# A change to a kernel

A Trainium2 kernel in raw Bass. Each change is traced through the code before it is run; then its result is given, and at the end why.

## The inputs

From the reference program:

~~~python
kernel_name = 'mk_gnn_resnorm_d4_gnn_r8_10d1a4'
~~~

The reference program's inputs, by name, type and shape:

~~~text
x: float32 [1250, 512]
src: int32 [21250]
dst: int32 [21250]
edge_attr_512: float32 [21250, 512]
L0_gnn_W1: float32 [512, 512]
L0_gnn_b1: float32 [512]
L0_gnn_W2: float32 [512, 512]
L0_gnn_b2: float32 [512]
L1_gnn_W1: float32 [512, 256]
L1_gnn_b1: float32 [256]
L1_gnn_W2: float32 [256, 512]
L1_gnn_b2: float32 [512]
L2_gnn_W: float32 [512, 512]
L2_gnn_b: float32 [512]
L3_gnn_W1: float32 [512, 512]
L3_gnn_b1: float32 [512]
L3_gnn_W2: float32 [512, 512]
L3_gnn_b2: float32 [512]
L3_gnn_gamma: float32 [512]
L3_gnn_beta: float32 [512]
~~~

## The kernel

This version passes the check below. Parts that the changes do not touch are left out, as marked.

~~~python
from contextlib import ExitStack
import concourse.bass as bass
from concourse import mybir
F32 = mybir.dt.float32
F32R = mybir.dt.float32r
BF16 = mybir.dt.bfloat16
F16 = mybir.dt.float16
I32 = mybir.dt.int32
ALU = mybir.AluOpType
ACT = mybir.ActivationFunctionType
AX = mybir.AxisListType
P = 128
N = 1250
D = 512
DH = 256
E = 21250
KC = D // P
NT = (N + P - 1) // P
TAIL = N - (NT - 1) * P
TPG = 4
GE = P * TPG
NG = (E + GE - 1) // GE
LAST = E - (NG - 1) * GE
LAST_P, LAST_R = divmod(LAST - P * 2, 2)
W = 38
NCODE = NT * W
CH = 418
CS = CH - 2
NCH = 3
CUTS = [(0, CH), (CH, 2 * CS + 2), (2 * CS + 2, N)]
BLOCK_SPAN = 7
BE = 256
NB = GE // BE
EW = 32
RING = 9
RING_C = 3
HOTS = 4
XRING = 3
ROWS_A = 32
Z_POOL, Z_DVE, Z_ACT = 2, 4, 8
FLAG_AT = 33
ACT_LOS = (2, 1, 2, 1)
NPAIR = NG // 2
LATE = 9
TURN_X = (18, 23)
GROUP_CUTS = (8, 16, 22, 28, 34, 38, NG)
GNODES, SLACK = 30, 24
NODE_CUTS = [0] + [GNODES * g - SLACK for g in GROUP_CUTS[:-1]] + [N]
NCUT = len(NODE_CUTS) - 1
SOON = 16
CMAX = max(b - a for a, b in zip(NODE_CUTS, NODE_CUTS[1:]))
XTILES = 4
TLAG = 3
BN_PARTS = ((0, 2 * P), (2 * P, 6 * P), (6 * P, N))
LN_SETS = ((0, 2), (2, 4), (4, 6), (6, 8), (8, 9), (9, 10))
PE_SUMS = (2, 3, 5, 6, 8, 9)
EPS = 1e-5
assert LAST_P == 1 and LAST_R == 0 and CS * (NCH - 1) + CH == N and NCODE <= 512 and NG == 2 + NT * HOTS and NG % 2 == 0 and NB * EW * 2 == P and not any(g % 2 for g in GROUP_CUTS)
assert BLOCK_SPAN * GE + 1 <= 4096 and BE < LAST < GE and (TPG * 2 + 3) * NG <= 512
def rows(j):
    return P if j < NT - 1 else TAIL
def gnn_kernel(nc, x, src, dst, edge_attr, w01, b01, w02, b02, w11, b11, w12, b12, w2, b2,
               w31, b31, w32, b32, gamma, beta, out, x3_dram):
    with ExitStack() as ctx:
        cursor = [(nc.sbuf_base + 31) // 32 * 32]
        def place(nbytes):
            at = cursor[0]
            cursor[0] += (nbytes + 31) // 32 * 32
            return at
        def at(name, shape, dtype, offset):
            return nc.alloc_sbuf_tensor_at(name, shape, dtype, offset=offset)
        def sb(name, shape, dtype):
            size = 2 if dtype in (BF16, F16) else 4
            n = 1
            for s in shape[1:]:
                n *= s
            return at(name, shape, dtype, place(n * size))
        def sem(name):
            return ctx.enter_context(nc.semaphore(name))
# ... lines 80 to 87 left out
        w2_s = sb("w2_s", [P, KC, D], F32)
        w01_s, w02_s = (at(n, [P, KC, D], F32, r_w + i * KC * D * 4) for i, n in enumerate(("w01_s", "w02_s")))
        w31_s, w32_s = (at(n, [P, KC, D], F32, r_w + i * KC * D * 4) for i, n in enumerate(("w31_s", "w32_s")))
        counts = at("counts", [P, NT, N], F32R, r_c)
        countsT = at("countsT", [P, NT, N], F32R, r_a)
        counts_x = at("counts_x", [P, NT, N], F32, r_c)
        countsT_x = at("countsT_x", [P, NT, N], F32, r_a)
        def f32(ap):
            return ap if ap.dtype == F32 else ap.bitcast(F32)
        def diagonal_of(c):
            main = c[:, :, :].rearrange("p j n -> p (j n)")[:, 0:(NT - 1) * (N + P)].rearrange("p (j r) -> p j r", r=N + P)[:, :, 0:P]
            return main, c[:, NT - 1, (NT - 1) * P:N]
        xT0 = at("xT0", [P, KC, N], F32, r_z)
        u_hi = at("u_hi", [P, NT, D], F32R, r_h)
# ... lines 102 to 148 left out
        def ea_slot(i):
            early = z2_lo_at // (TPG * D * 4)
            if early <= i < early + RING_C:
                return at(f"ea{i}", [P, TPG, D], F32, r_c + (XRING + i - early) * TPG * D * 4)
            return at(f"ea{i}", [P, TPG, D], F32, r_a + (i if i < early else i - RING_C) * TPG * D * 4)
# ... lines 154 to 162 left out
        cols = sb("cols", [P, 5, KC], F32)
# ... lines 164 to 169 left out
        hot_w = at("hot_w", [P, RING, TPG, EW], F32, w11_at)
        assert RING * TPG * EW <= 3 * D and w11_at + 4 * D * 4 <= w2_at
        zn = at("zn", [P, 2, D], F32, w2_at)
        h1 = at("h1", [P, KC, CMAX], F32, w2_at + 2 * D * 4)
        assert 2 * D + KC * CMAX <= KC * D
        base_i = sb("base_i", [1, 1 + NB, NG], I32)
# ... lines 176 to 190 left out
        degt = sb("degt", [P, 4, NT], F32)
        bn_st = sb("bn_st", [P, KC, NCUT, 6], F32)
        bn_mv = sb("bn_mv", [P, KC, 2], F32)
        bn_t = sb("bn_t", [P, 4, KC], F32)
        assert cursor[0] <= nc.sbuf_usable_end, cursor[0] - nc.sbuf_usable_end
        ps = ctx.enter_context(nc.psum_tensor("ps", [P, 8, 512], F32))
# ... lines 197 to 226 left out
        x3_copied = sem("x3_copied")
        pre_done, h1_ready, h2_done = sem("pre_done"), sem("h1_ready"), sem("h2_done")
        ea_loaded = [sem(f"ea_loaded{i}") for i in range(RING)]
        xg_loaded = [[sem(f"xg_loaded{i}_{r}") for r in range(TPG)] for i in range(XRING)]
# ... lines 231 to 237 left out
        w02_split, w2_split = sem("w02_split"), sem("w2_split")
        h1_hi0_ready, h1_f0_ready, z2_hi_ready = sem("h1_hi0_ready"), sem("h1_f0_ready"), sem("z2_hi_ready")
        h2_ready, bn_step, bn_sq, bn_ready = (
            sem("h2_ready"), sem("bn_step"), sem("bn_sq"), sem("bn_ready"))
        bn_calc, mv3_set = sem("bn_calc"), sem("mv3_set")
        std3_ready, rstd3_ready, nmr3_ready = sem("std3_ready"), sem("rstd3_ready"), sem("nmr3_ready")
        hn_dve, hn_act = sem("hn_dve"), sem("hn_act")
        def last_sum(j):
            return ps[0:rows(j), (j + 4) % 8, :] if j in PE_SUMS else xn[0:rows(j), j, :]
        out_stored = sem("out_stored")
        def node_rows(t):
            return t[0:(NT - 1) * P, :].rearrange("(j p) d -> p j d", p=P)
        def w_view(t):
            return t.rearrange("(k p) n -> p k n", p=P)
        def feature_cols(t):
            return t.rearrange("(c p) -> p c", p=P)
        def ea_rows(g):
            return edge_attr[g * GE:(g + 1) * GE, :].rearrange("(b p r) d -> p b (r d)", b=NB, r=2)
        def at_chunk(q):
            return GROUP_CUTS[q] + (1 if NCUT - 3 <= q < NCUT - 1 else 3)
        def pair_at(m):
            return 2 * m + (3 if m >= SOON else 4)
        def chunk_of(j):
            return (j * P + rows(j) - 1) // CS if j < NT - 1 else NCH - 1
        def act_lo(g):
            return range(TPG - ACT_LOS[g % HOTS], TPG)
        def tile_rows(g, r):
            return LAST_P if g == NG - 1 and r >= 2 else P
        def halves(i):
            return 2 * i, 2 * i + 1
        def chunk_ready(q):
            return 2 * GROUP_CUTS[q]
        def load_rows(queue, name, t):
            for a, b in ((0, ROWS_A), (ROWS_A, NG - 1)):
                queue.dma_start(row[name][a:b, :], t[a * GE:b * GE].rearrange("(g e) -> g e", e=GE)).then_inc(rows_loaded[name], 16)
            queue.dma_start(row[name][NG - 1:NG, 0:LAST], t[(NG - 1) * GE:E].rearrange("(a e) -> a e", a=1)).then_inc(rows_loaded[name], 16)
        block = ctx.enter_context(nc.Block())
        @block.sync
        def _(sp):
# ... lines 277 to 282 left out
            sp.dma_start(xn[0:TAIL, NT - 1, :], x[(NT - 1) * P:N, :]).then_inc(x_loaded[3], 16)
            sp.dma_start(cols[:, 0, :], feature_cols(b01), allow_slow_non_contiguous=True).then_inc(cols_loaded, 16)
            sp.dma_start(w02_s[:, :, :], w_view(w02)).then_inc(w02_loaded, 16)
            for t, b in ((b02_b, b02), (b11_b, b11), (b12_b, b12), (b2_b, b2)):
# ... lines 287 to 289 left out
            sp.dma_start(w2_s[:, :, :], w_view(w2)).then_inc(w2_loaded, 16)
            for i, b in enumerate((b31, b32, gamma, beta)):
                sp.dma_start(cols[:, 1 + i, :], feature_cols(b), allow_slow_non_contiguous=True).then_inc(cols_loaded, 16)
            sp.wait_ge(g_ready, NT)
            sp.dma_start(w31_s[:, :, :], w_view(w31)).then_inc(w3_loaded, 16)
            sp.dma_start(w32_s[:, :, :], w_view(w32)).then_inc(w3_loaded, 16)
            sp.wait_ge(agg_done[2], NCH * KC)
            def load(g):
                s = g % RING
                if g >= RING:
                    sp.wait_ge(scat_done, g - RING + 1)
                if g < NG - 1:
                    sp.dma_start(ea[s][:, :, :].rearrange("p (b r) d -> p b (r d)", b=NB), ea_rows(g)).then_inc(ea_loaded[s], 16)
                    return
                e0 = g * GE
                sp.dma_start(ea[s][:, 0:2, :].rearrange("p r d -> p (r d)"),
                             edge_attr[e0:e0 + BE, :].rearrange("(p r) d -> p (r d)", r=2)).then_inc(ea_loaded[s], 16)
                sp.dma_start(ea[s][0:LAST_P, 2:4, :].rearrange("p r d -> p (r d)"),
                             edge_attr[e0 + BE:e0 + BE + 2 * LAST_P, :].rearrange("(p r) d -> p (r d)", r=2)).then_inc(ea_loaded[s], 16)
# ... lines 309 to 342 left out
            def lo_hots(g):
                slot = g % HOTS
                if g >= HOTS:
                    pool.wait_ge(cnt_done, g - HOTS + 1)
                for r in range(act_lo(g)[0]):
                    ins = pool.tensor_scalar(hot_lo[:, slot, r, :], iota_n[:, 0:P], src_loT[:, r, g:g + 1], None, ALU.is_equal)
                ins.then_inc(lo_ready, 1)
# ... lines 350 to 376 left out
                def fix_load(g, r, attrs):
                    n = g * TPG + r
                    pool.tensor_copy(idx4[:, 0, 0:1], srcT_i[:, r:r + 1, bass.ds(g, 1)].rearrange("p a b -> p (a b)")).then_inc(fix_idx, 1)
                    pool.wait_ge(fix_idx, n + 1)
                    pool.sem_inc(idx_seen, 1)
                    pool.indirect_dma_start(out=xg[:, 0, 0, :], out_offset=None, in_=x3_dram[:, :],
                                            in_offset=bass.IndirectOffsetOnAxis(ap=idx4[:, 0, 0:1], axis=0)).then_inc(fix_x, 16)
                    pool.dma_start(xg[0:attrs.shape[0], 1, 0, :], attrs).then_inc(fix_e, 16)
                    pool.wait_ge(fix_added, n * KC + KC + 1)
# ... lines 386 to 393 left out
            def gather(g):
                slot = g % XRING
                for r in range(TPG if g < NG - 1 else 2):
                    if g >= XRING:
                        pool.wait_ge(add_done, TPG * (g - XRING) + r + 1)
                    pool.indirect_dma_start(out=xg[:, slot, r, :], out_offset=None, in_=x3_dram[:, :],
                                            in_offset=bass.IndirectOffsetOnAxis(ap=srcT_i[:, r, g:g + 1], axis=0)).then_inc(xg_loaded[slot][r], 16)
# ... lines 401 to 403 left out
        def _(act):
            def evac_T(n, j, dst_t):
                act.wait_ge(xT_done, n + 1)
                act.copy(dst_t[:, :, P * j:P * j + rows(j)],
                         ps[:, n % 2, :].rearrange("p (c n) -> p c n", c=KC)[:, :, 0:rows(j)]).then_inc(xT_evac, 1)
# ... lines 409 to 422 left out
            def act_hots(g):
                slot = g % HOTS
                if g >= HOTS:
                    act.wait_ge(cnt_done, g - HOTS + 1)
                for i, r in enumerate(act_lo(g)):
                    act.activation(hot_abs[:, slot, i, :], iota_n[:, 0:P], ACT.Abs, bias=src_loT[:, r, g:g + 1], scale=-1.0).then_inc(abs_ready, 1)
                for i, r in enumerate(act_lo(g)):
                    abs_made[0] += 1
                    act.wait_ge(abs_ready, abs_made[0])
                    ins = act.activation(hot_lo[:, slot, r, :], hot_abs[:, slot, i, :], ACT.Relu, bias=one_s[:, 0:1], scale=-1.0)
                ins.then_inc(act_lo_ready, 1)
            def evac_u(j):
                act.wait_ge(u_done, j + 1)
                act.copy(u_hi[0:rows(j), j, :], ps[0:rows(j), 2 + j % 2, :])
                act.copy(u_f[0:rows(j), j, :], ps[0:rows(j), 2 + j % 2, :]).then_inc(u_evac, 1)
# ... lines 438 to 448 left out
            def evac_agg(layer, nc_, emit):
                with act.Fori(0, NCH) as i:
                    for cc in range(nc_):
                        act.wait_ge(agg_done[layer], i * nc_ + cc + 1)
                        emit(cc, bass.ds(i * CS, CH))
# ... lines 454 to 456 left out
            act.wait_ge(cols_loaded, 80)
            evac_agg(0, KC, lambda cc, n: act.activation(h1_hi0[:, cc, n], ps[:, cc, 0:CH], ACT.Relu, bias=cols[:, 0, cc:cc + 1])
                     .then_inc(h1_hi0_ready, 1))
            act.wait_ge(w1_loaded, 32)
            act.copy(w11_hi[:, :, :], w11_s[:, :, :]).then_inc(w11_split, 1)
            def sqrt_var(n):
                act.wait_ge(ln_step, 2 * n + 2)
                act.activation(std[:, n % 2:n % 2 + 1], mv[:, n % 2, 1:2], ACT.Sqrt, bias=eps_s[:, 0:1]).then_inc(std_ready, 1)
            def copy_x1(j):
                act.wait_ge(xT_done, NT + j + 1)
                if j >= XTILES:
                    act.wait_ge(g_done, j - XTILES + 1)
                act.copy(x1_hi[:, j % XTILES, :, 0:rows(j)],
                         ps[:, 4 + j % 2, :].rearrange("p (c n) -> p c n", c=KC)[:, :, 0:rows(j)]).then_inc(x1_hi_ready, 1)
            def norm_and_turn(cT):
                for j in range(NT - 1):
                    sqrt_var(j)
                for t in range(3 * NT):
                    j, q = divmod(t, 3)
                    act.wait_ge(t_done, t + 1)
                    n0, n1 = 4 * P * q, min(4 * P * (q + 1), N)
                    act.copy(cT[0:rows(j), j, n0:n1], ps[0:rows(j), t % 4, 0:n1 - n0]).then_inc(t_evac, 1)
                    if t == 2:
                        sqrt_var(NT - 1)
                    if t in TURN_X:
                        copy_x1(TURN_X.index(t))
# ... lines 483 to 488 left out
            def relu_g(j):
                act.wait_ge(g_read, j + 1)
                act.activation(g_hi[0:rows(j), j, :], g_f[0:rows(j), j % 4, :], ACT.Relu)
                act.activation(g_f[0:rows(j), j % 4, :], g_f[0:rows(j), j % 4, :], ACT.Relu).then_inc(g_relu, 1)
            for j in range(len(TURN_X), NT):
                copy_x1(j)
# ... lines 495 to 504 left out
            def scale_x(j):
                act.wait_ge(x_ready, NT + j + 1)
                if j >= 2:
                    act.wait_ge(xs_ready, j - 1)
                if j == 0:
                    act.wait_ge(deg_ready, 1)
                act.activation(xs_f[0:rows(j), j % 2, :], xn[0:rows(j), j, :], ACT.Copy, scale=deg[0:rows(j), 1, j:j + 1])
                act.activation(xs_hi[0:rows(j), j, :], xn[0:rows(j), j, :], ACT.Copy, scale=deg[0:rows(j), 1, j:j + 1]).then_inc(xs_done, 1)
# ... lines 513 to 529 left out
            act.copy(hT[:, :, :], x3T[:, :, :]).then_inc(x3_copied, 1)
            def rectify(g):
                s = g % RING
                act.wait_ge(add_done, TPG * g + TPG)
                if g < NG - 1:
                    act.activation(ea[s][:, :, :], ea[s][:, :, :], ACT.Relu).then_inc(relu_done, 1)
                    return
                act.activation(ea[s][:, 0:2, :], ea[s][:, 0:2, :], ACT.Relu)
                act.activation(ea[s][0:LAST_P, 2:4, :], ea[s][0:LAST_P, 2:4, :], ACT.Relu).then_inc(relu_done, 1)
            def evac_pair(m):
                act.wait_ge(scat_done, 2 * m + 2)
                if m >= 2:
                    act.wait_ge(turn_done, m - 1)
                act.copy(zn[:, m % 2, :], ps[:, 4 + m % 2, :]).then_inc(zn_ready, 1)
            def hidden_chunk(q, f):
                n = NODE_CUTS[q + 1] - NODE_CUTS[q]
                act.wait_ge(pre_done, q * KC + f + 1)
                if q and f == 0:
                    act.wait_ge(h2_done, q * KC)
                act.activation(h1[:, f, 0:n], ps[:, 2 + f % 2, 0:n], ACT.Relu, bias=cols[:, 1, f:f + 1]).then_inc(h1_ready, 1)
            for g in range(NG + LATE):
                if g < NG:
                    rectify(g)
                if g % 2 == 0 and 2 <= g <= NG:
                    evac_pair(g // 2 - 1)
                for q in range(NCUT):
                    if g in (at_chunk(q) + 1, at_chunk(q) + 2):
                        for f in halves(g - at_chunk(q) - 1):
                            hidden_chunk(q, f)
            act.wait_ge(bn_step, 2 * KC)
            act.activation(bn_t[:, 0, :], bn_mv[:, :, 1:2].rearrange("p c a -> p (c a)"), ACT.Sqrt, bias=eps_s[:, 0:1]).then_inc(bn_sq, 1)
            act.wait_ge(bn_ready, 1)
            for n0, n1 in BN_PARTS:
                for cc in range(KC // 2, KC):
                    ins = act.activation(hT[:, cc, n0:n1], hT[:, cc, n0:n1], ACT.Identity, bias=bn_t[:, 3, cc:cc + 1], scale=bn_t[:, 2, cc:cc + 1])
                ins.then_inc(hn_act, 1)
            def normalise(i):
                act.wait_ge(nmr3_ready, i + 1)
                for j in range(*LN_SETS[i]):
                    act.activation(xn[0:rows(j), j, :], last_sum(j), ACT.Identity, bias=nmr3[0:rows(j), j:j + 1],
                                   scale=rstd3[0:rows(j), j:j + 1]).then_inc(x_ready, 1)
            for i, (a, b) in enumerate(LN_SETS):
                act.wait_ge(ln_step, 2 * (3 * NT + b))
                act.activation(std3[:, a:b], mv3[:, a:b, 1:2].rearrange("p j a -> p (j a)"), ACT.Sqrt, bias=eps_s[:, 0:1]).then_inc(std3_ready, 1)
                if i:
                    normalise(i - 1)
            normalise(len(LN_SETS) - 1)
        @block.vector
        def _(dve):
            steps = [0]
            def step(ins):
                steps[0] += 1
                ins.then_inc(prep, 1)
                dve.wait_ge(prep, steps[0])
            dve.memset(row["dst_i"][ROWS_A:NG, BE:GE], -1).then_inc(row_pad, 1)
            dve.memset(row["src_i"][ROWS_A:NG, BE:GE], 0).then_inc(row_pad, 1)
# ... lines 586 to 599 left out
            srcT = tabT[:, TPG:2 * TPG, :]
            step(dve.tensor_scalar(hiT_i[:, :, :], srcT_i[:, :, :], P.bit_length() - 1, None, ALU.logical_shift_right))
            dve.scalar_tensor_tensor(out=src_loT[:, :, :], in0=hiT_i[:, :, :], scalar=float(-P), in1=srcT,
                                     op0=ALU.mult, op1=ALU.add).then_inc(idx_ready, 1)
# ... lines 604 to 610 left out
            def counts_check(i):
                if i == 0:
                    dve.tensor_scalar(ltT[:, :, :], codeT[:, :, :], 1.0, None, ALU.is_ge).then_inc(checked, 1)
                if i == 1:
                    dve.wait_ge(checked, 1)
# ... lines 616 to 626 left out
                if i == 5:
                    dve.wait_ge(checked, 4)
                    dve.tensor_scalar(flag3[:, 2:3], flag3[:, 1:2], float(E), None, ALU.is_lt).then_inc(checked, 1)
                if i == 6:
                    dve.wait_ge(checked, 5)
# ... lines 632 to 636 left out
            def edge_windows():
                valid = valid_w[:, :, :]
                step(dve.tensor_tensor(relwT[:, :, :].rearrange("p (b r) g -> p b r g", b=NB), dstT.rearrange("p (b r) g -> p b r g", b=NB),
                                       base2_b.unsqueeze(2).to_broadcast([P, NB, 2, NG]), ALU.subtract))
                step(dve.tensor_scalar(valid, relwT[:, :, :], 0.0, None, ALU.is_ge))
                step(dve.scalar_tensor_tensor(out=valid, in0=relwT[:, :, :], scalar=float(EW), in1=valid, op0=ALU.is_lt, op1=ALU.mult))
                dve.tensor_reduce(bad_col[:, 1:2], valid.rearrange("p t g -> p (t g)"), AX.X, ALU.add).then_inc(bad_ready, 1)
            def order_check():
                lo_b, hi_b = (tabT[0:1, 2 * TPG + i, :] for i in (1, 2))
                cut1 = NG + NG - 1
                dve.tensor_tensor(gap[:, 0:NG], hi_b, lo_b, ALU.subtract)
                dve.tensor_tensor(gap[:, NG:cut1], lo_b[:, 1:NG], hi_b[:, 0:NG - 1], ALU.subtract)
                step(dve.tensor_tensor(gap[:, cut1:cut1 + NG // 2 - 1], lo_b[:, 2:NG:2],
                                       iota_n[0:1, 2 * GNODES - SLACK:GNODES * NG - SLACK:2 * GNODES], ALU.subtract))
                step(dve.tensor_reduce(flag3[:, 0:1], gap[:, :], AX.X, ALU.min))
            def join_flags():
                dve.wait_ge(bad_turned, 2)
                step(dve.tensor_reduce(flag3[:, 1:2], ps[0:1, 2, 0:P], AX.X, ALU.add))
                step(dve.tensor_scalar(flag3[:, 2:3], flag3[:, 1:2], float(E), None, ALU.is_lt))
                step(dve.scalar_tensor_tensor(out=flag3[:, 3:4], in0=flag3[:, 0:1], scalar=0.0, in1=flag3[:, 2:3],
                                              op0=ALU.is_lt, op1=ALU.max))
                dve.tensor_copy(flag_i[:, 1:2], flag3[:, 3:4]).then_inc(flag_ready, 1)
            dve.wait_ge(consts, 6)
            def code_hots(g):
                slot = g % HOTS
                if g >= HOTS:
                    dve.wait_ge(cnt_done, g - HOTS + 1)
                for r in range(TPG):
                    ins = dve.tensor_scalar(hot_code[:, slot, r, :], iota_c[:, :], codeT[:, r, g:g + 1], None, ALU.is_equal)
                ins.then_inc(hot_ready, 1)
            def add_counts(g):
                base = dve.value_load(base_i[0:1, 0, g:g + 1], min_val=0, max_val=N - W)
                if g + 2 < NG:
                    code_hots(g + 2)
                dve.wait_ge(cnt_done, g + 1)
                if g:
                    dve.wait_ge(cnt_added, g)
                win = counts[:, :, bass.ds(base, W)]
                dve.tensor_tensor(win, ps[:, 4 + g % HOTS, 0:NCODE].rearrange("p (h w) -> p h w", h=NT), f32(win), ALU.add).then_inc(cnt_added, 1)
            def low_u(j):
                dve.wait_ge(u_evac, j + 1)
                dve.tensor_tensor(u_lo[0:rows(j), j, :], u_f[0:rows(j), j, :], f32(u_hi[0:rows(j), j, :]),
                                  ALU.subtract).then_inc(u_ready, 1)
# ... lines 680 to 690 left out
            def diagonal(c, op, done):
                for d, i in zip(diagonal_of(c), (ident[:, :].unsqueeze(1).to_broadcast([P, NT - 1, P]), ident[:, 0:TAIL])):
                    dve.tensor_tensor(d, f32(d), i, op).then_inc(done, 1)
            def low_h0(c):
                for n in range(NCH * KC):
                    i, cc = divmod(n, KC)
                    nodes = slice(i * CS, i * CS + CH)
                    dve.wait_ge(h1_hi0_ready, n + 1)
                    dve.tensor_scalar(h1_f0[:, n % 2, :], ps[:, cc, 0:CH], cols[:, 0, cc:cc + 1], 0.0, ALU.add, ALU.max).then_inc(h1_f0_ready, 1)
                    dve.wait_ge(h1_f0_ready, n + 1)
                    dve.tensor_tensor(h1_lo0[:, cc, nodes], h1_f0[:, n % 2, :], h1_hi0[:, cc, nodes].bitcast(F32),
# ... lines 702 to 706 left out
            def in_degrees(c, cT):
                dve.tensor_reduce(deg[:, 2, 0:NT - 1], f32(cT[:, 0:NT - 1, :]), AX.X, ALU.add).then_inc(deg_step, 1)
                dve.tensor_reduce(deg[0:TAIL, 2, NT - 1:NT], f32(cT[0:TAIL, NT - 1, :]), AX.X, ALU.add).then_inc(deg_step, 1)
                diagonal(c, ALU.subtract, diag_taken)
# ... lines 711 to 714 left out
            with dve.If(irregular > 0):
# ... lines 716 to 718 left out
                with dve.Fori(0, TPG * NG) as t:
                    dve.tensor_scalar(fixc_dst[:, :], iota_n[:, :], ends[:, bass.ds(t, 1)], None, ALU.is_equal)
                    for h in range(NT):
                        dve.tensor_scalar(fixc_src[:, 0:rows(h)], iota_n[:, P * h:P * h + rows(h)],
                                          ends[:, bass.ds(t + TPG * NG, 1)], None, ALU.is_equal).then_inc(fixc_hot, 1)
                        dve.wait_ge(fixc_done, t * NT + h + 1)
                        for q, (n0, n1) in enumerate(CUTS):
# ... lines 726 to 736 left out
            def ln_begin(n, j, y_sum):
                dve.wait_ge(y_done, n + 1)
                y_sum(xn[0:rows(j), j, :], ps[0:rows(j), 4 + n % 2, :]).then_inc(y_read, 1)
                dve.wait_ge(y_read, n + 1)
                dve.bn_stats(stats[0:rows(j), n % 2, :], xn[0:rows(j), j, :]).then_inc(ln_step, 1)
                dve.wait_ge(ln_step, 2 * n + 1)
                dve.bn_aggr(mv[0:P if j < NT - 1 else TAIL, n % 2, :], stats[0:rows(j), n % 2, :]).then_inc(ln_step, 1)
            def ln_finish(n, j):
                dve.wait_ge(std_ready, n + 1)
                dve.reciprocal(rstd[0:rows(j), n % 2:n % 2 + 1], std[0:rows(j), n % 2:n % 2 + 1]).then_inc(rstd_ready, 1)
                dve.wait_ge(rstd_ready, n + 1)
                dve.tensor_scalar(xn[0:rows(j), j, :], xn[0:rows(j), j, :], mv[0:rows(j), n % 2, 0:1], rstd[0:rows(j), n % 2:n % 2 + 1],
                                  ALU.subtract, ALU.mult).then_inc(x_ready, 1)
            def layer_norm(layer, before, y_sum):
                for j in range(NT):
                    before(j)
                    ln_begin(NT * layer + j, j, y_sum(j))
                    if j:
                        ln_finish(NT * layer + j - 1, j - 1)
                ln_finish(NT * layer + NT - 1, NT - 1)
            def plus_x(j):
                return lambda xr, y: dve.tensor_tensor(xr, y, xr, ALU.add)
            layer_norm(0, lambda j: dve.wait_ge(xb_ready[0], j + 1), plus_x)
            edge_windows()
            order_check()
            def hidden_in(j):
                dve.wait_ge(x1_hi_ready, j + 1)
                dve.tensor_tensor(x1_lo[:, j % XTILES, :, 0:rows(j)], ps[:, 4 + j % 2, :].rearrange("p (c n) -> p c n", c=KC)[:, :, 0:rows(j)],
                                  x1_hi[:, j % XTILES, :, 0:rows(j)].bitcast(F32), ALU.subtract).then_inc(xT_evac, 1)
            def hidden_out(j):
                dve.wait_ge(g_done, j + 1)
                if j >= 4:
                    dve.wait_ge(g_ready, j - 3)
                dve.tensor_tensor(g_f[0:rows(j), j % 4, :], ps[0:rows(j), 6 + j % 2, 0:DH], b11_b[0:rows(j), :], ALU.add).then_inc(g_read, 1)
                dve.wait_ge(xT_done, NT + j + 1)
                dve.scalar_tensor_tensor(out=xn[0:rows(j), j, :], in0=b12_b[0:rows(j), :], scalar=deg[0:rows(j), 0, j:j + 1],
                                         in1=xn[0:rows(j), j, :], op0=ALU.mult, op1=ALU.add).then_inc(xb_ready[1], 1)
# ... lines 774 to 806 left out
            with dve.If(irregular > 0):
                with dve.Fori(0, NG) as g:
                    for rr in range(TPG):
                        n = g * TPG + rr
                        if rr == 0:
                            dve.wait_ge(fix_x, g * (16 * TPG) + 16)
                            dve.wait_ge(fix_e, g * (16 * TPG) + 16)
                        else:
                            dve.wait_ge(fix_x, g * (16 * TPG) + 16 * (rr + 1))
                            dve.wait_ge(fix_e, g * (16 * TPG) + 16 * (rr + 1))
                        dve.tensor_tensor(xg[:, 0, 0, :], xg[:, 0, 0, :], xg[:, 1, 0, :], ALU.add).then_inc(fix_msg, 1)
                        dve.wait_ge(fix_msg, n * 2 + 1)
                        dve.tensor_scalar(xg[:, 0, 0, :], xg[:, 0, 0, :], 0.0, None, ALU.max)
                        dve.tensor_scalar(fix_hot[:, :], iota_n[:, :],
                                          tabT[:, rr:rr + 1, bass.ds(g, 1)].rearrange("p a b -> p (a b)"), None,
                                          ALU.is_equal).then_inc(fix_msg, 1)
                        for cc in range(KC):
                            dve.wait_ge(fix_done, n * KC + cc + 1)
                            for q, (n0, n1) in enumerate(CUTS):
                                ins = dve.tensor_tensor(x3T[:, cc, n0:n1], ps[:, q, 0:n1 - n0], x3T[:, cc, n0:n1], ALU.add)
                            ins.then_inc(fix_added, 1)
                            dve.wait_ge(fix_added, n * KC + cc + 2)
                dve.memset(base_i[:, 1:1 + NB, :], N - EW).then_inc(win_cleared, 1)
                dve.memset(relwT[:, :, :], -1.0).then_inc(win_cleared, 1)
                dve.wait_ge(win_cleared, 2)
            dve.memset(mv3[:, :, :], 1.0).then_inc(mv3_set, 1)
            def add_rows(g):
                s, slot = g % RING, g % XRING
                dve.wait_ge(ea_loaded[s], 16 * (g // RING + 1) + 16 * (g == NG - 1))
                for r in range(TPG):
                    if g == NG - 1 and r >= 2:
                        dve.wait_ge(end_loaded[r - 2], 16)
                    else:
                        dve.wait_ge(xg_loaded[slot][r], 16 * (g // XRING + 1))
                    n = tile_rows(g, r)
                    dve.tensor_tensor(ea[s][0:n, r, :], ea[s][0:n, r, :], xg[0:n, slot, r, :], ALU.add).then_inc(add_done, 1)
                if g >= RING:
                    dve.wait_ge(scat_done, g - RING + 1)
                dve.tensor_tensor(hot_w[:, s, :, :], iota_n[:, 0:EW].unsqueeze(1).to_broadcast([P, TPG, EW]),
                                  relwT[:, :, g:g + 1].to_broadcast([P, TPG, EW]), ALU.is_equal).then_inc(win_ready, 1)
            def add_pair(m):
                bases = [dve.value_load(base_i[0:1, 1 + j % NB, 2 * m + j // NB:2 * m + j // NB + 1], min_val=0, max_val=N - EW)
                         for j in range(4)]
                dve.wait_ge(turn_done, m + 1)
                for j in range(4):
                    if m or j:
                        dve.wait_ge(win_added, 4 * m + j)
                    win = x3T[:, :, bass.ds(bases[j], EW)]
                    dve.tensor_tensor(win, win, ps[:, 6 + m % 2, :].rearrange("p (c w) -> p c w", c=KC)[:, :, EW * j:EW * j + EW],
                                      ALU.add).then_inc(win_added, 1)
            def add_chunk(q, cc):
                n0, n1 = NODE_CUTS[q], NODE_CUTS[q + 1]
                n = q * KC + cc
                dve.wait_ge(h2_done, n + 1)
                dve.scalar_tensor_tensor(out=hT[:, cc, n0:n1], in0=ps[:, cc % 2, 0:n1 - n0], scalar=cols[:, 2, cc:cc + 1],
                                         in1=hT[:, cc, n0:n1], op0=ALU.add, op1=ALU.add).then_inc(h2_ready, 1)
                dve.wait_ge(h2_ready, n + 1)
                ins = dve.bn_stats(bn_st[:, cc, q, :], hT[:, cc, n0:n1])
                if q == NCUT - 1:
                    ins.then_inc(bn_step, 1)
            for g in range(NG + LATE):
                if g < NG:
                    add_rows(g)
                for m in range(NPAIR):
                    if g == pair_at(m):
                        add_pair(m)
                for q in range(NCUT - 1):
                    if g in (at_chunk(q) + 5, at_chunk(q) + 7):
                        for cc in halves((g - at_chunk(q) - 5) // 2):
                            add_chunk(q, cc)
            for cc in range(KC):
                add_chunk(NCUT - 1, cc)
                dve.wait_ge(bn_step, 2 * cc + 1)
                dve.bn_aggr(bn_mv[:, cc, :], bn_st[:, cc, :, :].rearrange("p q s -> p (q s)")).then_inc(bn_step, 1)
            dve.wait_ge(bn_sq, 1)
            dve.reciprocal(bn_t[:, 1, :], bn_t[:, 0, :]).then_inc(bn_calc, 1)
            dve.wait_ge(bn_calc, 1)
            dve.tensor_tensor(bn_t[:, 2, :], bn_t[:, 1, :], cols[:, 3, :], ALU.mult).then_inc(bn_calc, 1)
            dve.wait_ge(bn_calc, 2)
            dve.tensor_tensor(bn_t[:, 1, :], bn_mv[:, :, 0:1].rearrange("p c a -> p (c a)"), bn_t[:, 2, :], ALU.mult).then_inc(bn_calc, 1)
            dve.wait_ge(bn_calc, 3)
            dve.tensor_tensor(bn_t[:, 3, :], cols[:, 4, :], bn_t[:, 1, :], ALU.subtract).then_inc(bn_ready, 1)
            dve.wait_ge(bn_ready, 1)
            dve.wait_ge(mv3_set, 1)
            def apply_bn(i):
                n0, n1 = BN_PARTS[i]
                for cc in range(KC // 2):
                    ins = dve.tensor_scalar(hT[:, cc, n0:n1], hT[:, cc, n0:n1], bn_t[:, 2, cc:cc + 1], bn_t[:, 3, cc:cc + 1], ALU.mult, ALU.add)
                ins.then_inc(hn_dve, 1)
            def last_stats(j):
                n = 3 * NT + j
                dve.wait_ge(y_done, n + 1)
                if j not in PE_SUMS:
                    dve.tensor_tensor(xn[0:rows(j), j, :], ps[0:rows(j), (j + 4) % 8, :], xn[0:rows(j), j, :], ALU.add).then_inc(y_read, 1)
                    dve.wait_ge(y_read, 3 * NT + sum(i not in PE_SUMS for i in range(j + 1)))
                dve.bn_stats(stats[0:rows(j), n % 2, :], last_sum(j)).then_inc(ln_step, 1)
                dve.wait_ge(ln_step, 2 * n + 1)
                dve.bn_aggr(mv3[0:rows(j), j, :], stats[0:rows(j), n % 2, :]).then_inc(ln_step, 1)
            def last_scale(i):
                a, b = LN_SETS[i]
                dve.wait_ge(std3_ready, i + 1)
                dve.reciprocal(rstd3[:, a:b], std3[:, a:b]).then_inc(rstd3_ready, 1)
                dve.wait_ge(rstd3_ready, i + 1)
                dve.scalar_tensor_tensor(out=nmr3[:, a:b], in0=mv3[:, a:b, 0:1].rearrange("p j a -> p (j a)"), scalar=-1.0, in1=rstd3[:, a:b],
                                         op0=ALU.mult, op1=ALU.mult).then_inc(nmr3_ready, 1)
            apply_bn(0)
            apply_bn(1)
            for i, (a, b) in enumerate(LN_SETS):
                for j in range(a, b):
                    last_stats(j)
                if i == 0:
                    apply_bn(2)
                else:
                    last_scale(i - 1)
            last_scale(len(LN_SETS) - 1)
        @block.tensor
        def _(pe):
            def transpose_x(n, j, src_t, ready, bank=0):
                ready(j)
                if n >= 2:
                    pe.wait_ge(xT_evac, n - 1)
                for cc in range(KC):
                    ins = pe.transpose(ps[:, bank + n % 2, P * cc:P * cc + rows(j)], src_t[0:rows(j), j, P * cc:P * cc + P],
                                       ident[0:rows(j), 0:rows(j)])
                ins.then_inc(xT_done, 1)
# ... lines 932 to 943 left out
            def turn_x(j):
                transpose_x(j, j, xn, lambda j: pe.wait_ge(x_loaded[j // 3], 16))
            turn_x(0)
            turn_x(1)
            def count_group(g):
                slot = g % HOTS
                pe.wait_ge(hot_ready, g + 1)
                pe.wait_ge(lo_ready, g + 1)
                pe.wait_ge(act_lo_ready, g + 1)
                if g >= HOTS:
                    pe.wait_ge(cnt_added, g - HOTS + 1)
                for r in range(TPG):
                    ins = pe.matmul(ps[:, 4 + slot, 0:NCODE], hot_lo[:, slot, r, :], hot_code[:, slot, r, :],
                                    start=(r == 0), stop=(r == TPG - 1))
                ins.then_inc(cnt_done, 1)
# ... lines 959 to 977 left out
            def general_counts():
                pe.sem_inc(fixc_added, 1)
                with pe.Fori(0, TPG * NG) as t:
                    for h in range(NT):
                        pe.wait_ge(fixc_hot, t * NT + h + 1)
                        pe.wait_ge(fixc_added, t * NT + h + 1)
                        for q, (n0, n1) in enumerate(CUTS):
                            ins = pe.matmul(ps[0:rows(h), 4 + q, 0:n1 - n0], fixc_src[:, 0:rows(h)], fixc_dst[:, n0:n1],
                                            start=True, stop=True)
                        ins.then_inc(fixc_done, 1)
            def aggregate(layer, blocks, parts, adj, ready):
                def products(parts, rhs, cc, n, first, last):
                    pairs = [(part, j) for j in range(NT) for part in parts]
                    for m, (part, j) in enumerate(pairs):
                        if cc == 0 and part is parts[0]:
                            pe.wait_ge(ready[0] if first else ready[1], j + 1)
                        ins = pe.matmul(ps[:, cc, 0:CH], part[0:rows(j), j, P * cc:P * cc + P], rhs[0:rows(j), j, n],
                                        start=(first and m == 0), stop=(last and m == len(pairs) - 1))
                    if last:
                        ins.then_inc(agg_done[layer], 1)
                def chunks(parts, rhs):
                    with pe.Fori(0, NCH) as i:
                        n = bass.ds(i * CS, CH)
                        for cc in range(blocks):
                            pe.wait_ge(agg_evac[layer], i * blocks + cc + 1)
                            products(parts if layer else parts[0:1], rhs, cc, n, True, layer > 0)
                        if layer == 0:
                            for cc in range(blocks):
                                products(parts[1:2], rhs, cc, n, False, True)
                chunks(parts, adj)
            def project(parts, kc, j, n):
                if n >= 2:
                    pe.wait_ge(y_read, n - 1)
                pairs = [(act_t, w, k) for act_t, w in parts for k in range(kc)]
                for m, (act_t, w, k) in enumerate(pairs):
                    ins = pe.matmul(ps[0:rows(j), 4 + n % 2, :], act_t[:, k, P * j:P * j + rows(j)], w[:, k, :],
                                    start=(m == 0), stop=(m == len(pairs) - 1))
                ins.then_inc(y_done, 1)
            def turn_x1(j):
                transpose_x(NT + j, j, xn, lambda j: pe.wait_ge(x_ready, j + 1), 4)
            def turn_counts(c):
                for t in range(3 * NT):
                    j, q = divmod(t, 3)
                    if t in TURN_X:
                        pe.wait_ge(y_read, NT)
                        turn_x1(TURN_X.index(t))
                    if t >= 4:
                        pe.wait_ge(t_evac, t - 3)
                    for i in range(4 * q, min(4 * q + 4, NT)):
                        ins = pe.transpose(ps[0:rows(j), t % 4, P * (i - 4 * q):P * (i - 4 * q) + rows(i)],
                                           f32(c[0:rows(i), i, P * j:P * j + rows(j)]), ident[0:rows(i), 0:rows(i)])
                    ins.then_inc(t_done, 1)
            def hidden(j):
                pe.wait_ge(xT_evac, NT + j + 1)
                if j >= 2:
                    pe.wait_ge(g_read, j - 1)
                pairs = [(t, w, k) for t, w in ((x1_hi, w11_hi), (x1_hi, w11_lo), (x1_lo, w11_hi)) for k in range(KC)]
                for m, (t, w, k) in enumerate(pairs):
                    ins = pe.matmul(ps[0:rows(j), 6 + j % 2, 0:DH], t[:, j % XTILES, k, 0:rows(j)], w[:, k, :],
                                    start=(m == 0), stop=(m == len(pairs) - 1))
                ins.then_inc(g_done, 1)
            def through_layers(regular):
                c, cT = (counts, countsT) if regular else (counts_x, countsT_x)
                def cut(*parts):
                    return [part if regular else part[:, :, :].bitcast(F32) for part in parts]
# ... lines 1043 to 1090 left out
            with pe.If(irregular > 0):
                pe.wait_ge(xT_evac, 3 * NT)
                pe.sem_inc(fix_added, 1)
                with pe.Fori(0, NG) as g:
                    for r in range(TPG):
                        n = g * TPG + r
                        pe.wait_ge(fix_msg, n * 2 + 2)
                        for cc in range(KC):
                            pe.wait_ge(fix_added, n * KC + cc + 1)
                            for q, (n0, n1) in enumerate(CUTS):
                                ins = pe.matmul(ps[:, q, 0:n1 - n0], xg[:, 0, 0, P * cc:P * cc + P], fix_hot[:, n0:n1],
                                                start=True, stop=True)
# ... lines 1103 to 1105 left out
            pe.wait_ge(w3_loaded, 32)
            def scatter(g):
                pe.wait_ge(relu_done, g + 1)
                pe.wait_ge(win_ready, g + 1)
                if g % 2 == 0 and g >= 4:
                    pe.wait_ge(zn_ready, g // 2 - 1)
                for r in range(2):
                    for b in range(NB):
                        at_w = EW * (g % 2 * NB + b)
                        ins = pe.matmul(ps[at_w:at_w + EW, 4 + g // 2 % 2, :], hot_w[:, g % RING, 2 * b + r, :], ea[g % RING][:, 2 * b + r, :],
                                        start=(r == 0), stop=(r == 1))
                ins.then_inc(scat_done, 1)
            def turn(m):
                pe.wait_ge(zn_ready, m + 1)
                if m >= 2:
                    pe.wait_ge(win_added, 4 * (m - 1))
                for cc in range(KC):
                    ins = pe.transpose(ps[:, 6 + m % 2, P * cc:P * cc + P], zn[:, m % 2, P * cc:P * cc + P], ident[:, :])
                ins.then_inc(turn_done, 1)
            def pre_chunk(q, f):
                n0, n1 = NODE_CUTS[q], NODE_CUTS[q + 1]
                if f == 0:
                    pe.wait_ge(win_added, chunk_ready(q))
                if q * KC + f >= 2:
                    pe.wait_ge(h1_ready, q * KC + f - 1)
                for k in range(KC):
                    ins = pe.matmul(ps[:, 2 + f % 2, 0:n1 - n0], w31_s[:, k, P * f:P * f + P], x3T[:, k, n0:n1],
                                    start=(k == 0), stop=(k == KC - 1))
                ins.then_inc(pre_done, 1)
            def out_chunk(q, cc):
                n = NODE_CUTS[q + 1] - NODE_CUTS[q]
                pe.wait_ge(h1_ready, q * KC + KC)
                if q * KC + cc >= 2:
                    pe.wait_ge(h2_ready, q * KC + cc - 1)
                for k in range(KC):
                    ins = pe.matmul(ps[:, cc % 2, 0:n], w32_s[:, k, P * cc:P * cc + P], h1[:, k, 0:n],
                                    start=(k == 0), stop=(k == KC - 1))
                ins.then_inc(h2_done, 1)
            for g in range(NG + LATE):
                if g < NG:
                    scatter(g)
                if g % 2 == 0 and 2 <= g <= NG:
                    turn(g // 2 - 1)
                for q in range(NCUT):
                    if g in (at_chunk(q), at_chunk(q) + 1):
                        for f in halves(g - at_chunk(q)):
                            pre_chunk(q, f)
                    if g in (at_chunk(q) + 3, at_chunk(q) + 5):
                        for cc in halves((g - at_chunk(q) - 3) // 2):
                            out_chunk(q, cc)
            for j in range(NT):
                for i, (n0, n1) in enumerate(BN_PARTS):
                    if n0 == j * P:
                        pe.wait_ge(hn_dve, i + 1)
                        pe.wait_ge(hn_act, i + 1)
                if j >= 8:
                    pe.wait_ge(y_read, 3 * NT + sum(i not in PE_SUMS for i in range(j - 7)))
                y = ps[0:rows(j), (j + 4) % 8, :]
                if j in PE_SUMS:
                    for cc in range(KC):
                        cols_c = slice(P * cc, P * cc + P)
                        pe.matmul(y[:, cols_c], ident[0:rows(j), 0:rows(j)], xn[0:rows(j), j, cols_c], start=True, stop=False)
                        ins = pe.matmul(y[:, cols_c], hT[:, cc, P * j:P * j + rows(j)], ident[:, :], start=False, stop=True)
                else:
                    for cc in range(KC):
                        ins = pe.transpose(y[:, P * cc:P * cc + P], hT[:, cc, P * j:P * j + rows(j)], ident[:, :])
                ins.then_inc(y_done, 1)
_INS = ['x', 'src', 'dst', 'edge_attr_512', 'L0_gnn_W1', 'L0_gnn_b1', 'L0_gnn_W2', 'L0_gnn_b2', 'L1_gnn_W1', 'L1_gnn_b1',
        'L1_gnn_W2', 'L1_gnn_b2', 'L2_gnn_W', 'L2_gnn_b', 'L3_gnn_W1', 'L3_gnn_b1', 'L3_gnn_W2', 'L3_gnn_b2',
        'L3_gnn_gamma', 'L3_gnn_beta']
_OUTS = [((1250, 512), 'float32')]
def kernel(**inputs):
# ... lines 1178 to 1183 left out
    for name in _INS:
        a = _np.ascontiguousarray(inputs[name])
        arrays[f"in_{name}_dram"] = a
        args.append(nc.dram_tensor(f"in_{name}_dram", a.shape, _mybir.dt.from_np(a.dtype), kind="ExternalInput").ap())
    for i, (shape, dtype) in enumerate(_OUTS):
        dt = _mybir.dt.from_np(_np.dtype(dtype))
        args.append(nc.dram_tensor(f"out_{i}_dram", shape, dt, kind="ExternalOutput").ap())
    args.append(nc.dram_tensor("x3_dram", (1250, 512), _mybir.dt.float32, kind="Internal").ap())
    gnn_kernel(nc, *args)
    r = _run(nc, [arrays], core_ids=[0])
    got = tuple(r.results[0][f"out_{i}_dram"] for i in range(len(_OUTS)))
    return got[0]
~~~

## The check

Each version is built for the chip and then run in the instruction-level simulator with its race detector on. The run must end, and the outputs must be finite and agree with the reference within bounds. A version can fail by a data race, a semaphore race, a deadlock, NaN or inf, wrong values, a read of memory that it has not written, or a refusal by the build. The simulator fills memory that was never written with NaN and refuses most reads of bytes that still belong to an earlier tile.

## Change 1, to the kernel above

~~~diff
--- before.py
+++ after.py
@@ -41,13 +41,19 @@
 FLAG_AT = 33
 ACT_LOS = (2, 1, 2, 1)
 NPAIR = NG // 2
-LATE = 9
 TURN_X = (18, 23)
-GROUP_CUTS = (8, 16, 22, 28, 34, 38, NG)
+GROUP_CUTS = (8, 16, 22, 28, 34, 38, 40, NG)
 GNODES, SLACK = 30, 24
 NODE_CUTS = [0] + [GNODES * g - SLACK for g in GROUP_CUTS[:-1]] + [N]
 NCUT = len(NODE_CUTS) - 1
 SOON = 16
+TURN_SOON = 18
+PRE_AT = ((11, 12), (19, 20), (25, 26), (31, 32), (35, 36), (38, 39), (40, 40))
+HIDDEN_AT = ((12, 13), (20, 21), (26, 27), (32, 33), (36, 37), (39, 40))
+OUT_AT = ((14, 16), (22, 24), (28, 30), (34, 36), (37, 38))
+ADD_AT = ((16, 18), (24, 26), (30, 32), (36, 37), (38, 39), (41, None))
+H1_COL = [0] * 6 + [NODE_CUTS[6] - NODE_CUTS[5], 0]
+H1_FREE = [0, 1, 2, 3, 4, 5, 5, 6]
 CMAX = max(b - a for a, b in zip(NODE_CUTS, NODE_CUTS[1:]))
 XTILES = 4
 TLAG = 3
@@ -253,8 +259,8 @@
             return t.rearrange("(c p) -> p c", p=P)
         def ea_rows(g):
             return edge_attr[g * GE:(g + 1) * GE, :].rearrange("(b p r) d -> p b (r d)", b=NB, r=2)
-        def at_chunk(q):
-            return GROUP_CUTS[q] + (1 if NCUT - 3 <= q < NCUT - 1 else 3)
+        def pieces(steps, g):
+            return [(q, 2 * i + c) for q, at_step in enumerate(steps) for i in range(2) if at_step[i] == g for c in range(2)]
         def pair_at(m):
             return 2 * m + (3 if m >= SOON else 4)
         def chunk_of(j):
@@ -545,17 +551,23 @@
                 n = NODE_CUTS[q + 1] - NODE_CUTS[q]
                 act.wait_ge(pre_done, q * KC + f + 1)
                 if q and f == 0:
-                    act.wait_ge(h2_done, q * KC)
-                act.activation(h1[:, f, 0:n], ps[:, 2 + f % 2, 0:n], ACT.Relu, bias=cols[:, 1, f:f + 1]).then_inc(h1_ready, 1)
-            for g in range(NG + LATE):
-                if g < NG:
-                    rectify(g)
-                if g % 2 == 0 and 2 <= g <= NG:
+                    act.wait_ge(h2_done, H1_FREE[q] * KC)
+                act.activation(h1[:, f, H1_COL[q]:H1_COL[q] + n], ps[:, 2 + f % 2, 0:n], ACT.Relu, bias=cols[:, 1, f:f + 1]).then_inc(h1_ready, 1)
+            for g in range(NG):
+                rectify(g)
+                if g % 2 == 0 and 2 <= g < 2 * TURN_SOON + 2:
                     evac_pair(g // 2 - 1)
-                for q in range(NCUT):
-                    if g in (at_chunk(q) + 1, at_chunk(q) + 2):
-                        for f in halves(g - at_chunk(q) - 1):
-                            hidden_chunk(q, f)
+                for q, f in pieces(HIDDEN_AT, g):
+                    hidden_chunk(q, f)
+                    if g == 2 * TURN_SOON + 1 and f == KC - 1:
+                        evac_pair(TURN_SOON)
+                if g == 2 * TURN_SOON + 3:
+                    evac_pair(TURN_SOON + 1)
+            for f in range(KC):
+                hidden_chunk(NCUT - 2, f)
+            evac_pair(NPAIR - 1)
+            for f in range(KC):
+                hidden_chunk(NCUT - 1, f)
             act.wait_ge(bn_step, 2 * KC)
             act.activation(bn_t[:, 0, :], bn_mv[:, :, 1:2].rearrange("p c a -> p (c a)"), ACT.Sqrt, bias=eps_s[:, 0:1]).then_inc(bn_sq, 1)
             act.wait_ge(bn_ready, 1)
@@ -833,7 +845,7 @@
             def add_rows(g):
                 s, slot = g % RING, g % XRING
                 dve.wait_ge(ea_loaded[s], 16 * (g // RING + 1) + 16 * (g == NG - 1))
-                for r in range(TPG):
+                for r in range(TPG) if g < NG - 1 else (2, 3, 0, 1):
                     if g == NG - 1 and r >= 2:
                         dve.wait_ge(end_loaded[r - 2], 16)
                     else:
@@ -864,16 +876,22 @@
                 ins = dve.bn_stats(bn_st[:, cc, q, :], hT[:, cc, n0:n1])
                 if q == NCUT - 1:
                     ins.then_inc(bn_step, 1)
-            for g in range(NG + LATE):
-                if g < NG:
-                    add_rows(g)
-                for m in range(NPAIR):
+            for g in range(NG):
+                add_rows(g)
+                for m in range(TURN_SOON):
                     if g == pair_at(m):
                         add_pair(m)
-                for q in range(NCUT - 1):
-                    if g in (at_chunk(q) + 5, at_chunk(q) + 7):
-                        for cc in halves((g - at_chunk(q) - 5) // 2):
-                            add_chunk(q, cc)
+                if g == NG - 1:
+                    add_pair(NPAIR - 2)
+                for q, cc in pieces(ADD_AT, g):
+                    add_chunk(q, cc)
+                if g == 2 * TURN_SOON + 2:
+                    add_pair(TURN_SOON)
+            add_chunk(NCUT - 3, 2)
+            add_pair(NPAIR - 1)
+            add_chunk(NCUT - 3, 3)
+            for cc in range(KC):
+                add_chunk(NCUT - 2, cc)
             for cc in range(KC):
                 add_chunk(NCUT - 1, cc)
                 dve.wait_ge(bn_step, 2 * cc + 1)
@@ -1138,21 +1156,32 @@
                 if q * KC + cc >= 2:
                     pe.wait_ge(h2_ready, q * KC + cc - 1)
                 for k in range(KC):
-                    ins = pe.matmul(ps[:, cc % 2, 0:n], w32_s[:, k, P * cc:P * cc + P], h1[:, k, 0:n],
+                    ins = pe.matmul(ps[:, cc % 2, 0:n], w32_s[:, k, P * cc:P * cc + P], h1[:, k, H1_COL[q]:H1_COL[q] + n],
                                     start=(k == 0), stop=(k == KC - 1))
                 ins.then_inc(h2_done, 1)
-            for g in range(NG + LATE):
-                if g < NG:
-                    scatter(g)
-                if g % 2 == 0 and 2 <= g <= NG:
+            for g in range(NG):
+                if g in (2 * TURN_SOON + 2, 2 * TURN_SOON + 4):
                     turn(g // 2 - 1)
-                for q in range(NCUT):
-                    if g in (at_chunk(q), at_chunk(q) + 1):
-                        for f in halves(g - at_chunk(q)):
-                            pre_chunk(q, f)
-                    if g in (at_chunk(q) + 3, at_chunk(q) + 5):
-                        for cc in halves((g - at_chunk(q) - 3) // 2):
-                            out_chunk(q, cc)
+                scatter(g)
+                if g % 2 == 0 and 2 <= g < 2 * TURN_SOON + 2:
+                    turn(g // 2 - 1)
+                if g == NG - 2:
+                    for cc in range(2):
+                        out_chunk(NCUT - 3, cc)
+                for q, cc in pieces(OUT_AT, g):
+                    out_chunk(q, cc)
+                for q, f in pieces(PRE_AT, g):
+                    pre_chunk(q, f)
+            out_chunk(NCUT - 3, 2)
+            turn(NPAIR - 1)
+            out_chunk(NCUT - 3, 3)
+            out_chunk(NCUT - 2, 0)
+            for f in range(KC):
+                pre_chunk(NCUT - 1, f)
+            for cc in range(1, KC):
+                out_chunk(NCUT - 2, cc)
+            for cc in range(KC):
+                out_chunk(NCUT - 1, cc)
             for j in range(NT):
                 for i, (n0, n1) in enumerate(BN_PARTS):
                     if n0 == j * P:
~~~

### Trace

1. Hunks in order.
 - Constants: `LATE` goes, `GROUP_CUTS` gains 40, and tables `PRE_AT`, `HIDDEN_AT`, `OUT_AT`, `ADD_AT`, `H1_COL`, `H1_FREE` appear. They touch `NODE_CUTS`, `NCUT`, `bn_st`.
 - `at_chunk` becomes `pieces`.
 - ACT: `h1` columns, the `h2_done` wait, the places of `evac_pair` (zn, banks 4/5) and `hidden_chunk` (banks 2/3).
 - DVE: row order of the last group; places of `add_pair` (banks 6/7, x3T) and `add_chunk` (banks 0/1, hT).
 - PE: `out_chunk` columns; places of `turn`, `pre_chunk`, `out_chunk`.

2. Numbers. NG = 42, NPAIR = 21, NCUT = 8. `NODE_CUTS` = 0, 216, 456, 636, 816, 996, 1116, 1176, 1250, so widths are 216, 240, 180, 180, 180, 120, 60, 74. CMAX stays 240, so the h1 assert reads 1024 + 960 = 1984 <= 2048. All cuts are even. `bn_st` goes from 672 to 768 bytes per partition, 96 more; the full total cannot be formed from the printed lines.

3. Is the node cut at 1176 sound? `order_check` compares `lo_b[:, 2:NG:2]` (20 values) with 36, 96, ..., 1176, so group 40 must start at or above 1176, or the irregular path runs. There the bases become N - EW = 1218, also above 1176. `chunk_ready(6)` = 80 is pairs 0..19; `chunk_ready(7)` = 84 is all 21. So `add_pair(20)` writes x3T from 1176 up while pre(6) reads 1116..1176: disjoint. Lines filling `base_i` are not printed.

4. h1 sharing. Chunk 5 holds columns 0:120, chunk 6 120:180, chunk 7 0:74.
 - hidden(6,0) waits `h2_done` >= 20: chunk 4, the last reader of 120:180, is finished. Chunk 5 may still be read, in other columns.
 - hidden(7,0) waits 24: chunk 5's four outputs are done; chunk 6 is read at 120:180. Disjoint again.
 - hidden(5,0) waits 20 and hidden(4,0) waits 16, as full reuse needs. `out_chunk` reads the same `H1_COL[q]` after `h1_ready >= 4q+4`.

5. Does `pieces` keep counter order? (40,40) gives (6,0),(6,1),(6,2),(6,3); (41,None) gives (5,0),(5,1). PE pre order is q0..q5 through 39, q6 at 40, q7 after the loop. Out order: q4 at 37 and 38, (5,0),(5,1) at 40, then (5,2),(5,3),(6,0), later (6,1..3), (7,*). ACT and DVE run the same indices ascending. Pairs: turns 0..17 at g = 2..36, 18 before scatter(38), 19 before scatter(40), 20 after; evacs 0..17, 18 at 37, 19 at 39, 20 after; add_pair 15 at 34, 16 at 35, 17 at 37, 18 at 38, 19 at 41, 20 after. Every index occurs once.

6. First trips. Chunk 0: pre at 11/12 waits `win_added` 16, met by add_pair(3) at DVE 10; hidden 12/13, out 14/16, add 16/18. out(0,2) at 16 waits `h2_ready` >= 1, from add(0,0) at DVE 16, whose `h2_done` 1 comes from PE 14. A middle trip, chunk 2: pre 25/26, win 44 = pairs 0..10, pair 10 at DVE 24. It runs through.

7. Could 36 and 37 lock? ACT 36: rectify, evac_pair(17) (`scat_done` 36 from PE 35), hidden(4,0) wanting `h2_done` 16. PE 36: scatter, turn(17), out(3,2) wanting `h2_ready` 13 and out(3,3) wanting 14, both from DVE 36. Those adds need `h2_done` 13, 14 from PE 34. Then pre(4,2) wants `h1_ready` 17, supplied by hidden(4,0). DVE 37: add_pair(17) needs turn(17); add(3,2),(3,3) need 15, 16. ACT 37: hidden(4,2),(4,3), then evac_pair(18) with `scat_done` 38 from PE 37's scatter. out(4,0),(4,1) at PE 37 want `h1_ready` 20, made before that evac, and `h2_ready` 15, 16. No cycle.

8. Steps 38 and 39. DVE 38: add(4,0),(4,1) need 17, 18 from PE 37; add_pair(18) needs turn(18), which PE does before scatter(38), wanting `zn_ready` 19 (ACT 37) and `win_added` 68. PE 38 then does out(4,2),(4,3) with `h2_ready` 17, 18 and pre(5,0) with `win_added` 76 from DVE 38. ACT 39: hidden(5,0) has `pre_done` 21 and `h2_done` 20; evac_pair(19) needs `scat_done` 40 from PE 39, whose pre(5,2),(5,3) want `h1_ready` 21, 22, already issued earlier on ACT.

9. The tightest place, PE 40: turn(19) wants `zn_ready` 20 and `win_added` 72; scatter(40) wants `zn_ready` 19; out(5,0),(5,1) want `h1_ready` 24 (ACT 40) and `h2_ready` 19, 20 (DVE 39). pre(6,0) wants `win_added` 80, from DVE 41: add_rows(41), then add_pair(19), needing turn(19), already before it on PE. pre(6,2) wants `h1_ready` 25 from hidden(6,0), behind rectify(41) on ACT, which needs only add_rows(41). PE's scatter(41) is not needed by any of these.

10. Tail. ACT: hidden(6,*) with `pre_done` 25..28, evac_pair(20) with `scat_done` 42, hidden(7,*). PE: out(5,2) wants `h2_ready` 21 from add(5,0) at DVE 41; turn(20) wants 21 and win 76; out(5,3) wants 22; out(6,0) wants 23 from add(5,2), which DVE does before add_pair(20). pre(7,0) wants 84 from add_pair(20), needing turn(20), past. pre(7,2) wants `h1_ready` 29 from hidden(7,0), with `h2_done` 24 from out(5,3). out(6,1) wants 24 from add(5,3); the rest alternate. It drains.

11. PSUM reuse. Moving turn(18) ahead of scatter(38): the turn writes bank 6, where add_pair(16) is finished (win 68). scatter(38) writes bank 5 after evac 17 (`zn_ready` 18); scatter(40) bank 4 after evac 18. turn(19) uses bank 7 after pair 17, turn(20) bank 6 after pair 18. Banks 2/3 are held by `h1_ready` idx-1, banks 0/1 by `h2_ready` idx-1. zn slot 1 for evac 19 waits `turn_done` 18. The rule in the Trainium skill's "PSUM — Partial Sum Buffer", guarding by bank and quadrant, is met by these waits. The final y banks follow `hn_act`, after all evacs.

12. Last group's order 2, 3, 0, 1: `add_done` still gains four, and rectify(41) waits 168. Printed gathers wait at most for group 38's rows. `ea_loaded[5]` waits 16*5 + 16 = 96, both pieces. The load behind `end_loaded` is not printed.

13. bn_st: chunk 6's bn_stats carry no increment, but the later chunk 7 bn_stats do, and `bn_step` is waited before bn_aggr. "PSUM — Partial Sum Buffer" in the Trainium skill states that the VectorE queue is strict FIFO, so the awaited completion covers the earlier ones. All eight slots per cc are written: add_chunk covers q = 0..7. Widths are all even, and the aggregate takes 48 values.

14. Weighing. No wait is unreachable, no buffer is reused early, and counts agree. The riskiest new access is hidden(7,0) overwriting h1 columns 0:74, closed by `act.wait_ge(h2_done, H1_FREE[q] * KC)` at 24. Residual doubt lies in the 96 bytes and unprinted lines. The forecast is a pass.

Verdict before the run: it passes the check (chance of passing: 89 in 100).

### Result

The version passed the check. It also gave the right result on a Trainium2 chip.

## Why change 1 passed

A near version deadlocked:

~~~text
DeadlockException: Deadlock detected!
simulate(): machine quiescent with 22 timeline(s) still parked — deadlock:
  Core 0: DVE waits for PE, PE waits for DVE.
  The program has branches, so an instruction said to be still to come may never run.
  Core 0: DVE is stuck at I-5914 (EventSemaphore, just before kernel.py:867): turn_done (Sem203) is 18 and must be >= 19. PE I-9928 (Matmult, kernel.py:1141) would add 1, but comes 13 instructions after I-9913, where PE is stuck; 2 more instructions would add to it.
[cut]
~~~

From that version to this one:

~~~diff
--- before.py
+++ after.py
@@ -52,5 +52,5 @@
 HIDDEN_AT = ((12, 13), (20, 21), (26, 27), (32, 33), (36, 37), (39, 40))
 OUT_AT = ((14, 16), (22, 24), (28, 30), (34, 36), (37, 38))
-ADD_AT = ((16, 18), (24, 26), (30, 32), (36, 38), (39, 40), (41, None))
+ADD_AT = ((16, 18), (24, 26), (30, 32), (36, 37), (38, 39), (41, None))
 H1_COL = [0] * 6 + [NODE_CUTS[6] - NODE_CUTS[5], 0]
 H1_FREE = [0, 1, 2, 3, 4, 5, 5, 6]
@@ -882,10 +882,10 @@
                     if g == pair_at(m):
                         add_pair(m)
-                if g == 2 * TURN_SOON + 2:
-                    add_pair(TURN_SOON)
                 if g == NG - 1:
                     add_pair(NPAIR - 2)
                 for q, cc in pieces(ADD_AT, g):
                     add_chunk(q, cc)
+                if g == 2 * TURN_SOON + 2:
+                    add_pair(TURN_SOON)
             add_chunk(NCUT - 3, 2)
             add_pair(NPAIR - 1)
~~~

The easiest place to break is the joint order of DVE and PE around groups 37 and 38. PE at 37 issues out_chunk(4,0) and (4,1), which wait for `h2_ready` 15 and 16; those come from add_chunk(3,2) and (3,3). Only then does PE reach turn(18), issued ahead of scatter(38).

DVE must therefore issue both adds before `add_pair(TURN_SOON)`, which waits for `turn_done` 19. Here `(36, 37)` in `ADD_AT` puts them at 37, and `add_pair(TURN_SOON)` at 38 follows the `pieces(ADD_AT, g)` loop.

The near version had `(36, 38)` and placed `add_pair(TURN_SOON)` before that loop. DVE then waited at `turn_done` 18 of 19 with the two adds behind it, while PE was parked before turn(18). The message names the DVE wait and PE's I-9913, but not PE's semaphore; it is likely out_chunk(4,0)'s `h2_ready` wait for 15, since only 14 had been posted. Either hunk alone would put the adds ahead (not run).

The deciding rule comes from the code: each engine meets its waits in its own program order, so a producer behind a wait cannot release it. The message confirms the DVE and PE cycle.

The trace in hindsight. Steps 7 and 8 decided it: they place add(3,2) and (3,3) at DVE 37, ahead of add_pair(18), and trace out(4,0) and (4,1) to `h2_ready` 15 and 16. That is the order the near version broke. Step 14 ranked the `h1` columns as the riskiest access instead; those are sound too. The result settles the doubt over the 96 added bytes in `bn_st` and, for the tested inputs, the doubts over the unprinted `base_i` and `end_loaded` lines in steps 3 and 12, which rested on left-out code.

To carry over. When a hand-written schedule moves work between two engines' in-order streams, list for each wait the producer and everything queued before it on its engine, and check that no producer stands behind a wait needing the waiter's later work.
